# A change to a kernel

A Trainium2 kernel in raw Bass. Each change is traced through the code before it is run; then its result is given, and at the end why.

## The reference

~~~python
import numpy as np
import jax
import jax.numpy as jnp
def _softmax(x, axis=-1):
    return jax.nn.softmax(x, axis=axis)
def _gelu(x):
    return jax.nn.gelu(x, approximate=True)
def _silu(x):
    return jax.nn.silu(x)
def _sigmoid(x):
    return jax.nn.sigmoid(x)
def _layernorm(x, axis=-1, eps=1e-05):
    m = jnp.mean(x, axis=axis, keepdims=True)
    v = jnp.var(x, axis=axis, keepdims=True)
    return (x - m) / jnp.sqrt(v + eps)
def _scatter_add(tgt, idx, src, axis=0):
    return tgt.at[idx].add(src)
def _segment_sum(src, seg, n):
    return jax.ops.segment_sum(src, seg, n)
kernel_name = 'mk_macaron_d1_jaxref_r4_4f53df'
def setup_inputs(seed: int=0):
    np.random.seed(seed)
    _w = jnp.asarray
    def _L0_attn_setup():
        import jax, jax.numpy as jnp
        import numpy as np
        B, S, D, H, R = (8, 256, 256, 8, 32)
        DH = D // H
        def _lowrank(xh, U, V, b):
            t = jnp.einsum('bshd,hrd->bshr', xh, V)
            return jnp.einsum('bshr,hdr->bshd', t, U) + b
        key = jax.random.key(seed)
        ks = jax.random.split(key, 10)
        p = lambda k, shape: jax.random.normal(k, shape, dtype=jnp.float32) * 0.02
        return {'x': jax.random.normal(ks[0], (B, S, D), dtype=jnp.float32), 'Uq': p(ks[1], (H, DH, R)), 'Vq': p(ks[2], (H, R, DH)), 'bq': p(ks[3], (H, DH)), 'Uk': p(ks[4], (H, DH, R)), 'Vk': p(ks[5], (H, R, DH)), 'bk': p(ks[6], (H, DH)), 'Uv': p(ks[7], (H, DH, R)), 'Vv': p(ks[8], (H, R, DH)), 'bv': p(ks[9], (H, DH))}
    _L0_attn_in = _L0_attn_setup()
    def _L0_ffn_setup():
        import math
        import jax, jax.numpy as jnp
        import numpy as np
        B, T, D = (4, 1024, 256)
        H = 16
        HD = D // H
        CAP = int(1024 * 0.125)
        DFF = int(D * 4 * 2 / 3)
        EPS = 1e-06
        def rmsnorm(x, g):
            return x * jax.lax.rsqrt(jnp.mean(x * x, axis=-1, keepdims=True) + EPS) * g
        key = jax.random.key(seed)
        ks = jax.random.split(key, 9)
        s = lambda k, shape: jax.random.normal(k, shape, jnp.float32) * 0.02
        return {'x': jax.random.normal(ks[0], (B, T, D), jnp.float32), 'w_router': s(ks[1], (D,)), 'W_qkv': s(ks[2], (3 * D, D)), 'W_out': s(ks[3], (D, D)), 'g1': jnp.ones((D,), jnp.float32), 'g2': jnp.ones((D,), jnp.float32), 'W1': s(ks[4], (DFF, D)), 'W2': s(ks[5], (DFF, D)), 'W3': s(ks[6], (D, DFF))}
    _L0_ffn_in = _L0_ffn_setup()
    _d = {'L0_attn_x': _L0_attn_in['x'], 'L0_attn_Uq': _L0_attn_in['Uq'], 'L0_attn_Vq': _L0_attn_in['Vq'], 'L0_attn_bq': _L0_attn_in['bq'], 'L0_attn_Uk': _L0_attn_in['Uk'], 'L0_attn_Vk': _L0_attn_in['Vk'], 'L0_attn_bk': _L0_attn_in['bk'], 'L0_attn_Uv': _L0_attn_in['Uv'], 'L0_attn_Vv': _L0_attn_in['Vv'], 'L0_attn_bv': _L0_attn_in['bv'], 'L0_ffn_w_router': _L0_ffn_in['w_router'], 'L0_ffn_W_qkv': _L0_ffn_in['W_qkv'], 'L0_ffn_W_out': _L0_ffn_in['W_out'], 'L0_ffn_g1': _L0_ffn_in['g1'], 'L0_ffn_g2': _L0_ffn_in['g2'], 'L0_ffn_W1': _L0_ffn_in['W1'], 'L0_ffn_W2': _L0_ffn_in['W2'], 'L0_ffn_W3': _L0_ffn_in['W3']}
    _x0 = _d['L0_attn_x']
    _d['L0_attn_x'] = jax.random.normal(jax.random.fold_in(jax.random.key(seed), 1), (8, 2048, 256), dtype=_x0.dtype)
    del _x0
    return _d
def reference(L0_attn_x, L0_attn_Uq, L0_attn_Vq, L0_attn_bq, L0_attn_Uk, L0_attn_Vk, L0_attn_bk, L0_attn_Uv, L0_attn_Vv, L0_attn_bv, L0_ffn_w_router, L0_ffn_W_qkv, L0_ffn_W_out, L0_ffn_g1, L0_ffn_g2, L0_ffn_W1, L0_ffn_W2, L0_ffn_W3):
    def _L0_attn_ref(x, Uq, Vq, bq, Uk, Vk, bk, Uv, Vv, bv):
        import jax, jax.numpy as jnp
        import numpy as np
        B, S, D, H, R = (8, 256, 256, 8, 32)
        DH = D // H
        def _lowrank(xh, U, V, b):
            t = jnp.einsum('bshd,hrd->bshr', xh, V)
            return jnp.einsum('bshr,hdr->bshd', t, U) + b
        b_, s_, _ = x.shape
        xh = x.reshape(b_, s_, H, DH)
        q = _lowrank(xh, Uq, Vq, bq)
        k = _lowrank(xh, Uk, Vk, bk)
        v = _lowrank(xh, Uv, Vv, bv)
        scores = jnp.einsum('bqhd,bkhd->bhqk', q, k) / DH ** 0.5
        attn = jax.nn.softmax(scores, axis=-1)
        out = jnp.einsum('bhqk,bkhd->bqhd', attn, v)
        return out.reshape(b_, s_, D)
    def _L0_ffn_ref(x, w_router, W_qkv, W_out, g1, g2, W1, W2, W3):
        import math
        import jax, jax.numpy as jnp
        import numpy as np
        B, T, D = (4, 1024, 256)
        H = 16
        HD = D // H
        CAP = int(1024 * 0.125)
        DFF = int(D * 4 * 2 / 3)
        EPS = 1e-06
        def rmsnorm(x, g):
            return x * jax.lax.rsqrt(jnp.mean(x * x, axis=-1, keepdims=True) + EPS) * g
        Bq, Tq, Dq = x.shape
        scores = x @ w_router
        _, idx = jax.lax.top_k(scores, CAP)
        x_sel = jnp.take_along_axis(x, idx[:, :, None], axis=1)
        h = rmsnorm(x_sel, g1)
        qkv = (h @ W_qkv.T).reshape(Bq, CAP, 3, H, HD)
        q, k, v = jnp.moveaxis(qkv, 2, 0)
        att = jnp.einsum('bqhd,bkhd->bhqk', q, k) / math.sqrt(HD)
        mask = jnp.triu(jnp.ones((CAP, CAP), bool), 1)
        att = jnp.where(mask, -jnp.inf, att)
        att = jax.nn.softmax(att, axis=-1)
        o = jnp.einsum('bhqk,bkhd->bqhd', att, v).reshape(Bq, CAP, Dq)
        x_attn = o @ W_out.T
        h2 = rmsnorm(x_sel + x_attn, g2)
        x_ff = jax.nn.silu(h2 @ W1.T) * (h2 @ W2.T) @ W3.T
        x_proc = x_sel + x_attn + x_ff
        out = x.at[jnp.arange(Bq)[:, None], idx].set(x_proc)
        return out
    x = L0_attn_x
    x = x + 0.5 * _L0_ffn_ref(_layernorm(x, axis=-1), L0_ffn_w_router, L0_ffn_W_qkv, L0_ffn_W_out, L0_ffn_g1, L0_ffn_g2, L0_ffn_W1, L0_ffn_W2, L0_ffn_W3)
    x = x + _L0_attn_ref(_layernorm(x, axis=-1), L0_attn_Uq, L0_attn_Vq, L0_attn_bq, L0_attn_Uk, L0_attn_Vk, L0_attn_bk, L0_attn_Uv, L0_attn_Vv, L0_attn_bv)
    x = x + 0.5 * _L0_ffn_ref(_layernorm(x, axis=-1), L0_ffn_w_router, L0_ffn_W_qkv, L0_ffn_W_out, L0_ffn_g1, L0_ffn_g2, L0_ffn_W1, L0_ffn_W2, L0_ffn_W3)
    return x
_drawn_inputs = setup_inputs
def setup_inputs(seed=0):
    import zlib
    import numpy as np
    out = dict(_drawn_inputs(seed))
    spreads = {'L0_ffn_g1': (1.0, 0.6), 'L0_ffn_g2': (1.0, 0.6)}
    factors = {'L0_attn_Uq': 8.0,
     'L0_attn_Vq': 8.0,
     'L0_attn_bq': 8.0,
     'L0_attn_Uk': 8.0,
     'L0_attn_Vk': 8.0,
     'L0_attn_Uv': 8.0,
     'L0_attn_Vv': 8.0,
     'L0_attn_bv': 4.111,
     'L0_ffn_w_router': 8.0,
     'L0_ffn_W_qkv': 8.0,
     'L0_ffn_W_out': 8.0,
     'L0_ffn_W1': 8.0,
     'L0_ffn_W2': 8.0,
     'L0_ffn_W3': 8.0}
    for name, (base, spread) in spreads.items():
        noise = np.random.default_rng([zlib.crc32(name.encode()), seed]).standard_normal(out[name].shape)
        drawn = base * np.exp(spread * noise) if base else spread * noise
        out[name] = jnp.asarray(drawn.astype(out[name].dtype))
    for name, factor in factors.items():
        out[name] = (out[name] * factor).astype(out[name].dtype)
    return out
~~~

## The kernel

This version passes the check below. Parts that the changes do not touch are left out, as marked.

~~~python
from contextlib import ExitStack, contextmanager
import concourse.bass as bass
from concourse import mybir
P = 128
F32 = mybir.dt.float32
F32R = mybir.dt.float32r
U32 = mybir.dt.uint32
I32 = mybir.dt.int32
ALU = mybir.AluOpType
ACT = mybir.ActivationFunctionType
AX = mybir.AxisListType
B, S, D = 8, 2048, 256
T = S // P
H, DH = 8, 32
HG = P // DH
NG = H // HG
CAP = 128
# ... lines 18 to 38 left out
def score_pass(nc, tag, x, add, w_router, y, scores):
    adding = add is not None
    with ExitStack() as ctx:
        used = ctx.enter_context(cleared_semaphores(nc))
        def sb(name, shape, dt=F32):
            return ctx.enter_context(nc.sbuf_tensor(f"{tag}_{name}", shape, dt))
        def sem(name):
            handle = nc.alloc_semaphore(f"{tag}_{name}")
# ... lines 47 to 49 left out
        ab = sb("add", [P, 2, T, D]) if adding else None
# ... lines 51 to 80 left out
        def _(sp):
# ... lines 82 to 97 left out
        def _(pool):
# ... lines 99 to 112 left out
        def _(dve):
# ... lines 114 to 154 left out
        def _(act):
# ... lines 156 to 176 left out
        def _(pe):
# ... lines 178 to 180 left out
def pick_tokens(nc, tag, scores, picked):
    with ExitStack() as ctx:
        used = ctx.enter_context(cleared_semaphores(nc))
        def sb(name, shape, dt=F32):
            return ctx.enter_context(nc.sbuf_tensor(f"{tag}_{name}", shape, dt))
        def sem(name):
            handle = nc.alloc_semaphore(f"{tag}_{name}")
# ... lines 188 to 191 left out
        index = sb("index", [B, CAP], U32)
# ... lines 193 to 206 left out
        def _(sp):
            sp.dma_start(sc[:], scores.rearrange("(b t) p -> b (t p)", b=B)).then_inc(loaded, 16)
        @block.gpsimd
        def _(pool):
# ... lines 211 to 217 left out
        def _(dve):
            own = Chain(dve, own_done)
            dve.wait_ge(loaded, 16)
            for r in range(CAP // 8):
                eight = slice(8 * r, 8 * r + 8)
                own.step(nc.vector.max(top[:, eight], sc[:]))
                own.step(nc.vector.max_index(index[:, eight], top[:, eight], sc[:]))
                if r < CAP // 8 - 1:
                    own.step(nc.vector.match_replace(sc[:], top[:, eight], sc[:], LOWEST))
            nc.vector.tensor_copy(indexf[:], index[:]).then_inc(indices_done, 1)
# ... lines 228 to 232 left out
        def _(pe):
# ... lines 234 to 236 left out
def routed_ffn(nc, tag, x, add, picked, w_qkvT, w_outT, g1, g2, w1T, w2T, w3T, y):
    adding = add is not None
    NB = 4
    ROUNDS = B // NB
    NC = D // P
    PAIRS = P // (2 * FD)
    GH = P // FD
    with ExitStack() as ctx:
        used = ctx.enter_context(cleared_semaphores(nc))
        def sb(name, shape, dt=F32):
            return ctx.enter_context(nc.sbuf_tensor(f"{tag}_{name}", shape, dt))
        def sem(name):
            handle = nc.alloc_semaphore(f"{tag}_{name}")
            used.append(handle)
            return handle
        wqkv = sb("wqkv", [P, NC, 3 * D])
        wout = sb("wout", [P, NC, D])
        w1 = sb("w1", [P, NC, DFF])
        w2 = sb("w2", [P, NC, DFF])
        w3 = sb("w3", [P, DFF_TILES, D])
        gain = sb("gain", [P, 2, NC])
# ... lines 258 to 271 left out
        hT = sb("hT", [P, NC, NB, P])
        qT = sb("qT", [P, NC, NB, P])
        v = sb("v", [P, NB, D])
        kspread = sb("kspread", [P, NB, NC, GH, P])
# ... lines 276 to 279 left out
        odd = sb("odd", [P, 2, NC, P])
        oT = sb("oT", [P, NC, NB, P])
# ... lines 282 to 314 left out
        exp_done = sem("exp_done")
# ... lines 316 to 352 left out
        def _(sp):
# ... lines 354 to 365 left out
        def _(pool):
# ... lines 367 to 378 left out
            with pool.Fori(0, ROUNDS) as i:
# ... lines 380 to 385 left out
                for s in range(NB):
                    index = chosen[:, s:s + 1]
                    nc.gpsimd.indirect_dma_start(
                        out=xs[:, s, :], out_offset=None, in_=x,
                        in_offset=bass.IndirectOffsetOnAxis(ap=index, axis=0)).then_inc(x_in[s], 16)
                    if adding:
                        nc.gpsimd.indirect_dma_start(
                            out=ads[:, s, :], out_offset=None, in_=add,
                            in_offset=bass.IndirectOffsetOnAxis(ap=index, axis=0)).then_inc(x_in[s], 16)
# ... lines 395 to 412 left out
                for s in range(NB):
                    pool.wait_ge(row_done, at(s))
                    pool.sem_inc(scatter_turn, 1)
                    index = chosen[:, s:s + 1]
                    nc.gpsimd.indirect_dma_start(
                        out=y, out_offset=bass.IndirectOffsetOnAxis(ap=index, axis=0), in_=row[:, s, :],
# ... lines 419 to 421 left out
        def _(dve):
# ... lines 423 to 427 left out
            with dve.Fori(0, ROUNDS) as i:
# ... lines 429 to 463 left out
                for s in range(NB):
                    for g in range(NC):
# ... lines 466 to 478 left out
                for s in range(NB):
                    dve.wait_ge(exp_done, at(s))
                    own.step(nc.vector.reduce_sum(rowsum[:, s], att[:, s], AX.X))
                    nc.vector.reciprocal(rowsum[:, s], rowsum[:, s]).then_inc(recip_done, 1)
                for s in range(NB):
                    o = ps[:, BANK_O + s % 2, :].rearrange("p (g two t) -> p two g t", g=NC, two=2)
# ... lines 485 to 525 left out
        def _(act):
            act.wait_ge(weights_in, WEIGHTS)
            with act.Fori(0, ROUNDS) as i:
# ... lines 529 to 543 left out
                for g in range(NC):
# ... lines 545 to 547 left out
                for g in range(NC):
# ... lines 549 to 552 left out
                for s in range(NB):
                    act.wait_ge(shifted_done, at(s))
                    nc.scalar.activation(att[:, s], att[:, s], ACT.Exp, scale=float(FD) ** -0.5).then_inc(exp_done, 1)
# ... lines 556 to 569 left out
                for g in range(NC):
# ... lines 571 to 595 left out
        def _(pe):
            pe.wait_ge(weights_in, WEIGHTS)
            pe.wait_ge(consts, 6)
            with pe.Fori(0, ROUNDS) as i:
                def at(s):
                    return i * NB + s + 1
                for s in range(NB):
# ... lines 603 to 605 left out
                    for g in range(NC):
# ... lines 607 to 609 left out
                pe.wait_ge(hT_done, i * NC + NC)
                for s in range(NB):
                    for c in range(NC):
                        last = nc.tensor.matmul(ps[:, BANK_V + s // 2, (s % 2) * D:(s % 2 + 1) * D], hT[:, c, s, :],
                                                wqkv[:, c, 2 * D:3 * D], start=(c == 0), stop=(c == NC - 1))
                last.then_inc(v_done, 1)
                for which, bank in ((1, BANK_K), (0, BANK_Q)):
                    for g in range(NC):
                        for c in range(NC):
                            last = nc.tensor.matmul(ps[:, bank + g, :], wqkv[:, c, which * D + g * P:which * D + (g + 1) * P],
                                                    hT[:, c].rearrange("p s t -> p (s t)"), start=(c == 0),
                                                    stop=(c == NC - 1))
                last.then_inc(qk_done, 1)
                pe.wait_ge(qT_copied, i * NC + NC)
# ... lines 624 to 655 left out
                for s in range(NB):
                    pe.wait_ge(oT_done, at(s))
                    for c in range(NC):
                        last = nc.tensor.matmul(ps[:, BANK_W + s, 0:D], oT[:, c, s, :],
                                                wout[:, c, :], start=(c == 0), stop=(c == NC - 1))
                    last.then_inc(proj_done, 1)
                for s in range(NB):
                    pe.wait_ge(h2_done, at(s))
                    for g in range(NC):
# ... lines 665 to 667 left out
                pe.wait_ge(h2T_done, i * NC + NC)
                def up(s):
# ... lines 670 to 672 left out
                    for w, bank in ((w1, u), (w2, u + 2)):
                        for n in range(2):
                            for c in range(NC):
                                last = nc.tensor.matmul(ps[:, bank + n, 0:DFF_HALF], hT[:, c, s, :],
                                                        w[:, c, n * DFF_HALF:(n + 1) * DFF_HALF], start=(c == 0),
                                                        stop=(c == NC - 1))
# ... lines 679 to 700 left out
def project(nc, tag, x, lowrank, biases, v_bias, qk, v_dram):
    with ExitStack() as ctx:
        used = ctx.enter_context(cleared_semaphores(nc))
        def sb(name, shape, dt=F32):
            return ctx.enter_context(nc.sbuf_tensor(f"{tag}_{name}", shape, dt))
        def sem(name):
            handle = nc.alloc_semaphore(f"{tag}_{name}")
# ... lines 708 to 754 left out
        def _(pool):
# ... lines 756 to 760 left out
        def _(sp):
            sp.wait_ge(zeroed, 2)
            for n, (u, vt) in enumerate(lowrank):
# ... lines 764 to 797 left out
        def _(dve):
# ... lines 799 to 849 left out
        def _(act):
# ... lines 851 to 875 left out
        def _(pe):
# ... lines 877 to 891 left out
                                pe.wait_ge(xh_done, b * T + n * TQ + TQ)
                            for g in range(NG):
                                last = nc.tensor.transpose(pT[:, g, t * P:(t + 1) * P],
                                                           xb[:, k, n * TQ + t, g * P:(g + 1) * P], ident[:])
                        last.then_inc(turned, 1)
                    turn(0)
                    for n in range(NQ):
                        at = b * NQ + n
                        pe.wait_ge(xT_copied, at * NG + NG)
                        if n + 1 < NQ:
                            turn(n + 1)
                        for m in range(2 * NG):
                            pe.wait_ge(lo_done, (at - 1) * 4 + m + 1) if n > 0 else pe.wait_ge(lo_done, at * 4)
                            nc.tensor.matmul(pqk[:, m, :], w[:, m // NG, m % NG, :], xT[:, n % 2, m % NG, :],
                                             start=True, stop=True).then_inc(qk_done, 1)
                        pe.wait_ge(v_copied, at * 2)
                        for t in range(TQ):
                            for g in range(NG):
                                last = nc.tensor.matmul(pv[:, t // 2, (t % 2) * D + g * P:(t % 2) * D + (g + 1) * P],
                                                        xT[:, n % 2, g, t * P:(t + 1) * P], w[:, 2, g, :],
                                                        start=True, stop=True)
                        last.then_inc(v_done, 1)
def attend(nc, tag, qk, v_dram, out):
    UQ = 512
    NU = S // UQ
    NC = S // P
    QT = UQ // P
# ... lines 919 to 925 stand in the diff
    pool_chunks = [c for c in range(NC) if SUMMED_BY[c] == "P"]
    dve_chunks = [c for c in range(NC) if SUMMED_BY[c] == "D"]
    raw_chunks = [c for c in range(NC) if SUMMED_BY[c] == "R"]
    SCALE = float(DH) ** -0.5
    with ExitStack() as ctx:
        used = ctx.enter_context(cleared_semaphores(nc))
        def sb(name, shape, dt=F32):
            return ctx.enter_context(nc.sbuf_tensor(f"{tag}_{name}", shape, dt))
        def psum(name, shape):
            return ctx.enter_context(nc.psum_tensor(f"{tag}_{name}", shape, F32))
        def sem(name):
            handle = nc.alloc_semaphore(f"{tag}_{name}")
            used.append(handle)
            return handle
        qs = sb("qs", [STACK + 1, NQB, HG, UQ], F32R)
        ks = sb("ks", [STACK + 1, NG, HG, S], F32R)
        v = sb("v", [P, NG, NC, P])
        probs = sb("probs", [P, RING, UQ])
        pool_sum = sb("pool_sum", [P, 2, HG, UQ])
        dve_sum = sb("dve_sum", [P, 2, HG, UQ])
        part_max = sb("part_max", [P, HG, QT, 2])
        neg_max = sb("neg_max", [P, HG, QT])
        max_row = sb("max_row", [QT, HG, P], F32R)
        ones = sb("ones", [P, P])
        ident = sb("ident", [P, P])
        oT = sb("oT", [P, UQ])
        zT = sb("zT", [P, UQ])
        rz = sb("rz", [P, QT, HG])
        o = sb("o", [P, 2, QT, HG, DH])
        ps_max = psum("ps_max", [P, 2, 2, 512])
        ps_s = psum("ps_s", [P, 2, UQ])
        ps_acc = psum("ps_acc", [P, UQ])
        ps_misc = psum("ps_misc", [P, 512])
        load_turn = sem("load_turn")
        consts = sem("consts")
        ones_row = sem("ones_row")
        q_in = [sem(f"q_in{n}") for n in range(NQB)]
        k_in = [sem(f"k_in{n}") for n in range(NG)]
        v_in = [sem(f"v_in{n}") for n in range(NG)]
        max_scores = sem("max_scores")
        part_max_done = sem("part_max_done")
        neg_max_done = sem("neg_max_done")
        max_turned = sem("max_turned")
        max_row_done = sem("max_row_done")
        max_in = [sem(f"max_in{h}") for h in range(HG)]
        scores = sem("scores")
        exp_done = sem("exp_done")
        pv_done = sem("pv_done")
        pool_added = sem("pool_added")
        dve_added = sem("dve_added")
        z_done = sem("z_done")
        oT_done = sem("oT_done")
        zT_done = sem("zT_done")
        z_turned = sem("z_turned")
        rz_done = sem("rz_done")
        o_turned = sem("o_turned")
        o_done = sem("o_done")
        o_out = [sem(f"o_out{n}") for n in range(2)]
        adds_pool = (len(pool_chunks) - 1) * HG
        adds_dve = (len(dve_chunks) - 1) * HG
        block = ctx.enter_context(nc.Block())
        @block.sync
        def _(sp):
            def load_q(b, un):
                g, u, k = un // NU, un % NU, un % NQB
                src = qk[bass.ds(b, 1)].rearrange("a part g (h d) s -> part g d (a h) s", h=HG)
                cols = slice(u * UQ, (u + 1) * UQ)
                for r, part in enumerate((0, 1, 0)):
                    sp.dma_start(qs[r * DH:(r + 1) * DH, k].bitcast(F32), src[part, g, :, :, cols]
                                 ).then_inc(q_in[k], 16)
            def load_kv(b, g):
                src = qk[bass.ds(b, 1)].rearrange("a part g (h d) s -> part g d (a h) s", h=HG)
                for r, part in enumerate((0, 0, 1)):
                    sp.dma_start(ks[r * DH:(r + 1) * DH, g].bitcast(F32), src[part, NG + g]).then_inc(k_in[g], 16)
                sp.dma_start(v[:, g], v_dram[bass.ds(b * S, S), g * P:(g + 1) * P]
                             .rearrange("(c p) d -> p c d", p=P)).then_inc(v_in[g], 16)
            def max_rows(b, un):
                n = b * BU + un + 1
                for h in range(HG):
                    sp.wait_ge(max_row_done, n * HG + h + 1)
                    sp.dma_start(qs[STACK:STACK + 1, (un + 1) % NQB, h, :].bitcast(F32)
                                 .rearrange("a (t q) -> a t q", t=QT),
                                 max_row[:, h, :].bitcast(F32)).then_inc(max_in[h], 16)
            load_q(0, 0)
            load_kv(0, 0)
            load_q(0, 1)
            load_kv(0, 1)
            load_q(0, 2)
            max_rows(0, -1)
            def batch(b, after):
                for un in range(BU):
                    sp.wait_ge(scores, (b * BU + un) * TILES)
                    sp.sem_inc(load_turn, 1)
                    ahead = un + 3
                    load_q(b if ahead < BU else after, ahead % BU)
                    if un == NU:
                        sp.wait_ge(pv_done, (b * BU + un) * TILES)
                        sp.sem_inc(load_turn, 1)
                        load_kv(after, 0)
                    max_rows(b, un)
                sp.wait_ge(pv_done, (b + 1) * BU * TILES)
                sp.sem_inc(load_turn, 1)
                load_kv(after, 1)
            with sp.Fori(0, B - 1) as b:
                batch(b, b + 1)
            batch(B - 1, 0)
            for k in range(NQB):
                units = [u for u in range(B * BU + 3) if u % NQB == k]
                sp.wait_ge(q_in[k], len(units) * 48)
            for g in range(NG):
                sp.wait_ge(k_in[g], (B + 1) * 48)
                sp.wait_ge(v_in[g], (B + 1) * 16)
            for h in range(HG):
                sp.wait_ge(max_in[h], (B * BU + 1) * 16)
        @block.gpsimd
        def _(pool):
            nc.gpsimd.memset(ones[:], 1.0).then_inc(consts, 1)
            pool.wait_ge(consts, 1)
            nc.gpsimd.affine_select(out=ident[:], in_=ones[:], compare_op=ALU.is_equal, fill=0.0, base=0,
                                    pattern=[[-1, P]], channel_multiplier=1).then_inc(consts, 1)
            with pool.Fori(0, B) as b:
                for un in range(BU):
                    unit = b * BU + un
                    acc = pool_sum[:, un % 2]
                    for n, c in enumerate(pool_chunks[1:]):
                        for h in range(HG):
                            j = c * HG + h
                            pool.wait_ge(exp_done, unit * TILES + j + 1)
                            if n == 0:
                                if un >= 2:
                                    pool.wait_ge(z_done, unit - 1)
                                else:
                                    pool.wait_ge(z_done, b * BU)
                                first = probs[:, (pool_chunks[0] * HG + h) % RING]
                            else:
                                pool.wait_ge(pool_added, unit * adds_pool + (n - 1) * HG + h + 1)
                                first = acc[:, h]
                            nc.gpsimd.tensor_tensor(acc[:, h], first, probs[:, j % RING], ALU.add
                                                    ).then_inc(pool_added, 1)
        @block.vector
        def _(dve):
            nc.vector.memset(ks[STACK:STACK + 1].bitcast(F32), 1.0).then_inc(ones_row, 1)
            def part_max_of(unit, m):
                h, t, half = m // (2 * QT), m // 2 % QT, m % 2
                if m % (2 * QT) == 0:
                    dve.wait_ge(neg_max_done, (unit - 1) * HG + h + 1) if not isinstance(unit, int) or unit > 0 else None
                dve.wait_ge(max_scores, (unit * TILES // 2 if isinstance(unit, int) else unit * (TILES // 2)) + m + 1)
                nc.vector.reduce_max(part_max[:, h, t, half:half + 1], ps_max[:, m % 2], AX.XY
                                     ).then_inc(part_max_done, 1)
                if m % (2 * QT) == 2 * QT - 1:
                    dve.wait_ge(part_max_done, unit * (TILES // 2) + m + 1)
                    if not isinstance(unit, int) or unit > 0:
                        dve.wait_ge(max_turned, (unit - 1) * HG + h + 1)
                    nc.vector.tensor_reduce(neg_max[:, h], part_max[:, h], AX.X, ALU.max, negate=True
                                            ).then_inc(neg_max_done, 1)
            for m in range(TILES // 2):
                part_max_of(0, m)
            for m in range(LEAD // 2):
                part_max_of(1, m)
            with dve.Fori(0, B) as b:
                for un in range(BU):
                    unit = b * BU + un
                    def add(c, h):
                        j = c * HG + h
                        acc = dve_sum[:, un % 2, h]
                        dve.wait_ge(exp_done, unit * TILES + j + 1)
                        k = dve_chunks.index(c) - 1
                        if k == 0:
                            if un >= 2:
                                dve.wait_ge(z_done, unit - 1)
                            else:
                                dve.wait_ge(z_done, b * BU)
                            first = probs[:, (dve_chunks[0] * HG + h) % RING]
                        else:
                            dve.wait_ge(dve_added, unit * adds_dve + (k - 1) * HG + h + 1)
                            first = acc
                        nc.vector.tensor_tensor(acc, first, probs[:, j % RING], ALU.add).then_inc(dve_added, 1)
                    def invert(prev):
                        dve.wait_ge(z_turned, prev + 1)
                        dve.wait_ge(o_done, prev)
                        nc.vector.reciprocal(rz[:], ps_misc[:].rearrange("p (t h d) -> p t h d", t=QT, h=HG)[:, :, :, 0]
                                             ).then_inc(rz_done, 1)
                    def normalize(prev, k):
                        dve.wait_ge(rz_done, prev + 1)
                        dve.wait_ge(o_turned, prev + 1)
                        if k >= 2:
                            dve.wait_ge(o_out[k % 2], b * BU * 8 + (k // 2) * 16)
                        else:
                            dve.wait_ge(o_out[k % 2], b * BU * 8)
                        nc.vector.tensor_tensor(
                            o[:, k % 2], ps_misc[:].rearrange("p (t h d) -> p t h d", t=QT, h=HG),
                            rz[:].unsqueeze(3).to_broadcast([P, QT, HG, DH]), ALU.mult).then_inc(o_done, 1)
                    for j in range(TILES):
                        if j % 2 == 1:
                            m = (j + LEAD) // 2
                            if m < TILES // 2:
                                part_max_of(unit + 1, m)
                            else:
                                part_max_of(unit + 2, m - TILES // 2)
                        if un > 0 and j == CLOSE_AT + 5:
                            invert(unit - 1)
                        if un > 0 and j == CLOSE_AT + 9:
                            normalize(unit - 1, un - 1)
                        c, h = divmod(j - 4, HG)
                        if c in dve_chunks[1:]:
                            add(c, h)
                    for j in range(TILES, TILES + 4):
                        c, h = divmod(j - 4, HG)
                        if c in dve_chunks[1:]:
                            add(c, h)
                invert(b * BU + BU - 1)
                normalize(b * BU + BU - 1, BU - 1)
        @block.scalar
        def _(act):
            def row_of_max(unit, h):
                act.wait_ge(max_turned, unit * HG + h + 1)
                act.wait_ge(max_in[h], unit * 16)
                nc.scalar.copy(max_row[:, h, :], ps_misc[0:QT, 0:P]).then_inc(max_row_done, 1)
            for h in range(HG):
                row_of_max(0, h)
            with act.Fori(0, B) as b:
                for un in range(BU):
                    unit = b * BU + un
                    def free(j):
                        act.wait_ge(pv_done, unit * TILES + j - RING + 1)
                        c, h = divmod(j - RING, HG)
                        before = 1 if c < 0 else 0
                        c %= NC
                        if c in pool_chunks:
                            n = max(pool_chunks.index(c), 1)
                            act.wait_ge(pool_added, (unit - before) * adds_pool + (n - 1) * HG + h + 1)
                        elif c in dve_chunks:
                            n = max(dve_chunks.index(c), 1)
                            act.wait_ge(dve_added, (unit - before) * adds_dve + (n - 1) * HG + h + 1)
                        else:
                            act.wait_ge(z_done, unit + 1 - before)
                    def copy_acc(n):
                        act.wait_ge(pv_done, n * TILES)
                        act.wait_ge(o_turned, n - 1)
                        nc.scalar.copy(oT[:], ps_acc[:]).then_inc(oT_done, 1)
                    def copy_z(n):
                        act.wait_ge(z_done, n)
                        act.wait_ge(z_turned, n - 1)
                        nc.scalar.copy(zT[:], ps_misc[:]).then_inc(zT_done, 1)
                    def store(n, k):
                        g, u = k // NU, k % NU
                        act.wait_ge(o_done, n)
                        act.dma_start(out[bass.ds(b * S + u * UQ, UQ), g * P:(g + 1) * P]
                                      .rearrange("(t p) c -> p t c", p=P),
                                      o[:, k % 2].rearrange("p t h d -> p t (h d)")).then_inc(o_out[k % 2], 16)
                    for j in range(TILES):
                        act.wait_ge(scores, unit * TILES + j + 1)
                        if un > 0 or j >= RING:
                            free(j)
                        elif j == 0:
                            act.wait_ge(z_done, unit)
                        nc.scalar.activation(probs[:, j % RING], ps_s[:, j % 2], ACT.Exp, scale=SCALE
                                             ).then_inc(exp_done, 1)
                        if un > 0:
                            if j == PV_LAG:
                                copy_acc(unit)
                            if j == CLOSE_AT + 2:
                                copy_z(unit)
                            if j == CLOSE_AT + 14:
                                store(unit, un - 1)
                        if j in MAX_AT:
                            row_of_max(unit + 1, MAX_AT.index(j))
                copy_acc(b * BU + BU)
                copy_z(b * BU + BU)
                store(b * BU + BU, BU - 1)
            for k in range(2):
                act.wait_ge(o_out[k], B * BU // 2 * 16)
        @block.tensor
        def _(pe):
            def score_for_max(unit, un, m):
                h, t, c = m // (4 * QT), m // 4 % QT, m % 4
                g = un % BU // NU
                if m % 2 == 0:
                    p = unit * (TILES // 2) + m // 2
# ... lines 1205 to 1210 left out
            def turn_max(unit, h, first=False):
                pe.wait_ge(neg_max_done, unit * HG + h + 1)
                nc.tensor.transpose(ps_misc[0:QT, 0:P], neg_max[:, h], ident[:]).then_inc(max_turned, 1)
            pe.wait_ge(consts, 2)
            pe.wait_ge(ones_row, 1)
            pe.wait_ge(q_in[0], 48)
            pe.wait_ge(k_in[0], 48)
            for m in range(TILES):
                score_for_max(0, 0, m)
            pe.wait_ge(q_in[1], 48)
            for h in range(HG):
                if h > 0:
                    pe.wait_ge(max_row_done, h)
                turn_max(0, h)
            for m in range(LEAD):
                score_for_max(1, 1, m)
            with pe.Fori(0, B) as b:
                for un in range(BU):
                    unit = b * BU + un
                    g, u = un // NU, un % NU
                    def pv(n, k, j):
                        c, h = divmod(j, HG)
                        pe.wait_ge(exp_done, n * TILES + j + 1)
                        if j == 0:
                            pe.wait_ge(oT_done, n)
                        nc.tensor.matmul(ps_acc[h * DH:(h + 1) * DH, :], v[:, k // NU, c, h * DH:(h + 1) * DH],
                                         probs[:, j % RING], start=(c == 0), stop=(c == NC - 1)).then_inc(pv_done, 1)
                    def sum_keys(n, k):
                        pe.wait_ge(pool_added, n * adds_pool + adds_pool)
                        pe.wait_ge(dve_added, n * adds_dve + adds_dve)
                        parts = [pool_sum[:, k % 2], dve_sum[:, k % 2]]
                        count = len(parts) + len(raw_chunks)
                        for i in range(count):
                            for h in range(HG):
                                if i < len(parts):
                                    src = parts[i][:, h]
                                else:
                                    src = probs[:, (raw_chunks[i - len(parts)] * HG + h) % RING]
                                last = nc.tensor.matmul(ps_misc[h * DH:(h + 1) * DH, :], ones[:, 0:DH], src,
                                                        start=(i == 0), stop=(i == count - 1))
                        last.then_inc(z_done, 1)
                    def turn_z(n):
                        pe.wait_ge(zT_done, n)
                        for t in range(QT):
                            last = nc.tensor.transpose(ps_misc[:, t * P:(t + 1) * P], zT[:, t * P:(t + 1) * P], ident[:])
                        last.then_inc(z_turned, 1)
                    def turn_o(n):
                        pe.wait_ge(rz_done, n)
                        pe.wait_ge(oT_done, n)
                        for t in range(QT):
                            last = nc.tensor.transpose(ps_misc[:, t * P:(t + 1) * P], oT[:, t * P:(t + 1) * P], ident[:])
                        last.then_inc(o_turned, 1)
                    if u == 0:
                        pe.wait_ge(v_in[g], b * 16 + 16)
                    pvs = []
                    for j in range(TILES):
                        c, h = divmod(j, HG)
                        if j < HG:
                            pe.wait_ge(max_in[h], unit * 16 + 16)
                        pe.wait_ge(exp_done, unit * TILES + j - 1) if j > 1 or un > 0 else pe.wait_ge(exp_done, unit * TILES)
                        nc.tensor.matmul(ps_s[:, j % 2], ks[:, g, h, c * P:(c + 1) * P], qs[:, un % NQB, h, :],
                                         start=True, stop=True).then_inc(scores, 1)
                        m = j + LEAD
                        if m == TILES:
                            k2 = (un + 2) % NQB
                            n2 = un + 2
                            pe.wait_ge(q_in[k2], (b * (BU // NQB) + n2 // NQB + 1) * 48)
                            if n2 % NU == 0:
                                pe.wait_ge(k_in[n2 // NU % NG], (b + n2 // BU + 1) * 48)
                        if m < TILES:
                            score_for_max(unit + 1, un + 1, m)
                        else:
                            score_for_max(unit + 2, un + 2, m - TILES)
                        if j >= PV_LAG:
                            pv(unit, un, j - PV_LAG)
                        elif un > 0:
                            pv(unit - 1, un - 1, TILES - PV_LAG + j)
                        if un > 0:
                            if j == CLOSE_AT:
                                pe.wait_ge(max_row_done, unit * HG + HG)
                                sum_keys(unit - 1, un - 1)
                            if j == CLOSE_AT + 4:
                                turn_z(unit)
                            if j == CLOSE_AT + 7:
                                turn_o(unit)
                        if j in MAX_AT:
                            i = MAX_AT.index(j)
                            if i == 0:
                                pe.wait_ge(o_done, unit)
                            else:
                                pe.wait_ge(max_row_done, (unit + 1) * HG + i)
                            turn_max(unit + 1, i)
                for j in range(TILES - PV_LAG, TILES):
                    pv(b * BU + BU - 1, BU - 1, j)
                pe.wait_ge(max_row_done, (b * BU + BU) * HG + HG)
# ... lines 1306 to 1313 stand in the diff
    after_ffn = nc.dram_tensor("after_ffn", [B * S, D], F32).ap()
    attention = nc.dram_tensor("attention", [B * S, D], F32).ap()
    scores = nc.dram_tensor("router_scores", [P, P], F32).ap()
    qk = nc.dram_tensor("qk_parts", [B, 2, 2 * NG, P, S], F32).ap()
    v_dram = nc.dram_tensor("v_tokens", [B * S, D], F32).ap()
    ffn_weights = (w_qkvT, w_outT, g1, g2, w1T, w2T, w3T)
    with nc.sbuf_tensor("picked", [P, B], U32) as picked:
        score_pass(nc, "s1", x, None, w_router, after_ffn, scores)
        pick_tokens(nc, "t1", scores, picked[:])
        routed_ffn(nc, "f1", x, None, picked[:], *ffn_weights, after_ffn)
        project(nc, "pr", after_ffn, [(qU, qVt), (kU, kVt), (vU, vVt)], [qb, kb], vb, qk, v_dram)
        attend(nc, "at", qk, v_dram, attention)
        score_pass(nc, "s2", after_ffn, attention, w_router, out, scores)
        pick_tokens(nc, "t2", scores, picked[:])
        routed_ffn(nc, "f2", after_ffn, attention, picked[:], *ffn_weights, out)
def kernel(L0_attn_x, L0_attn_Uq, L0_attn_Vq, L0_attn_bq, L0_attn_Uk, L0_attn_Vk, L0_attn_bk, L0_attn_Uv, L0_attn_Vv,
           L0_attn_bv, L0_ffn_w_router, L0_ffn_W_qkv, L0_ffn_W_out, L0_ffn_g1, L0_ffn_g2, L0_ffn_W1, L0_ffn_W2,
           L0_ffn_W3):
    import numpy as np
    import concourse.bacc as bacc
    from concourse.bass_utils import run_bass_kernel_spmd
    def columns(a):
        return np.ascontiguousarray(np.asarray(a).reshape(-1, P).T)
    def turned(a):
        return np.ascontiguousarray(np.swapaxes(np.asarray(a), -1, -2))
    arrays = {
        "x": np.ascontiguousarray(np.asarray(L0_attn_x).reshape(B * S, D)),
# ... lines 1341 to 1350 left out
    args = [nc.dram_tensor(f"in_{n}", a.shape, mybir.dt.from_np(a.dtype), kind="ExternalInput").ap()
            for n, a in arrays.items()]
    out = nc.dram_tensor("out", [B * S, D], F32, kind="ExternalOutput").ap()
    macaron_block(nc, *args, out)
    result = run_bass_kernel_spmd(nc, [{f"in_{n}": a for n, a in arrays.items()}], core_ids=[0])
    return result.results[0]["out"].reshape(B, S, D)
~~~

## The check

Each version is built for the chip and then run in the instruction-level simulator with its race detector on. The run must end, and the outputs must be finite and agree with the reference within bounds. A version can fail by a data race, a semaphore race, a deadlock, NaN or inf, wrong values, a read of memory that it has not written, or a refusal by the build. The simulator fills memory that was never written with NaN and refuses most reads of bytes that still belong to an earlier tile. The race detector takes semaphore waits and drains, with what follows from them, as order. Queue order serves between TensorE's matmuls and transposes, except in the row-tile case below; on another engine it does not order a compute instruction's write after an earlier compute instruction's read, whatever the distance. It also counts as data races, when nothing orders them, two engines on one PSUM bank and 32-partition quadrant, reads included; two matmuls from different row tiles of one tiling mode into one bank and quadrant; and two Pool instructions in which different Q7 cores both read or both write the same 16 partitions, the cores being counted from each operand's start partition. A wait on an engine's compute instruction covers its earlier compute instructions. Most reads of SBUF or PSUM bytes last written under another tensor's name are refused, padding included.

## Change 1, to the kernel above

~~~diff
--- before.py
+++ after.py
@@ -919,7 +919,7 @@
     TILES = NC * HG
     BU = NG * NU
     STACK = 3 * DH
-    RING = 4 * HG
+    RING = 5 * HG
     PV_LAG = 6
     LEAD = 4 * NC // HG
     NQB = 4
@@ -1306,8 +1306,8 @@
                 sum_keys(b * BU + BU - 1, BU - 1)
                 turn_z(b * BU + BU)
                 turn_o(b * BU + BU)
-SUMMED_BY = "PPDPPDPPPDPPPPDR"
-CLOSE_AT = 10
+SUMMED_BY = "PDPPDPPDPPDPDPRR"
+CLOSE_AT = 8
 MAX_AT = (26, 30, 36, 54)
 def macaron_block(nc, x, qU, qVt, qb, kU, kVt, kb, vU, vVt, vb, w_router, w_qkvT, w_outT, g1, g2, w1T, w2T, w3T,
                   out):
~~~

### Trace

1. Hunks, in order. `RING = 4 * HG` becomes `5 * HG`: 16 slots become 20 in `probs`, touching every `% RING` and `free(j)`. `SUMMED_BY` changes the pool, dve and raw chunk lists and the values of `pool_added` and `dve_added`. `CLOSE_AT` 10 becomes 8, which moves `sum_keys`, `copy_z`, `turn_z`, `invert`, `turn_o`, `normalize` and `store`.

2. Constants: HG=4, NC=16, TILES=64, BU=8, LEAD=16, PV_LAG=6. Pool chunks are 0,2,3,5,6,8,9,11,13 (`adds_pool`=32), dve chunks 1,4,7,10,12 (`adds_dve`=16), raw chunks 14,15.

3. Space in `attend`, bytes per partition: qs 32768, ks 65536, v 16384, probs 40960, the two sums 32768, oT and zT 4096, o 4096, max_row 2048, ones and ident 1024, the small ones 256, picked 32. The total is 199968, against about 212992 usable, so it fits.

4. Does the ring hold the first operand of each sum long enough? Dve chunk 1 (tiles 4..7) is read by the add of chunk 4 (tiles 16..19). Slot 4 is refilled at j=24, where `free(24)` gives c=1, n=1 and waits `dve_added` for that add. Tile 16 precedes tile 24, so the wait can be met. Pool chunk 0 is read with chunk 2, and `free(20)` waits for that add. Both hold inside a unit.

5. Now a unit boundary. Slots come from `j % RING` with j restarting at 0, and 64 % 20 = 4. Tiles 44..59 of a unit sit in slots 4..19, and tiles 60..63 in slots 0..3. The next unit's tile 0 goes to slot 0. Its last occupant is tile 60, not tile 44. `free(0)` waits `pv_done` ≥ unit*64 - 19, which is tile 44, and chunk (-5)%16=11, pool. Nothing there waits for tile 60.

6. Is tile 60 consumed earlier by another route? On PE, `pv(unit - 1, un - 1, TILES - PV_LAG + j)` reaches tile 60 at j=2. Before it in the same trip comes the score matmul, behind `pe.wait_ge(exp_done, unit * TILES + j - 1)` = unit*64+1. That count is reached only once the new unit's tile 0 has been exponentiated into slot 0. So for un>0 the overwrite always precedes the read. Tile 61 at j=3 waits unit*64+2, tile 62 at j=4 waits +3, tile 63 at j=5 waits +4: each finds its slot refilled.

7. Is this a race? The new write is followed by its `exp_done` increment, then the PE wait, then the read, so write and read are ordered. The two writes are ordered too: scores for j=0 wait unit*64-1, which covers tile 60, and tile 3's score waits unit*64+2, which covers tile 63. The read of slots 0..3 by `pv` is followed by the next writes at j=20..23, where `free` waits `pv_done` for tiles 0..3 of the new unit, issued later. Order is complete; the content is wrong.

8. `sum_keys` at j=8 reads raw chunk 15 as `(15*4+h) % 20` = 0..3, again the new unit's tiles 0..3, ordered by `exp_done`. It precedes the j=20 write because the `scores` increment for j=20 comes from a later matmul. Chunk 14 in slots 16..19 is intact until j=16, and `free(12)` waits `z_done` ≥ unit.

9. Other readers across the boundary: slot 4 held tile 44 (pool chunk 11), covered by `free(0)`; slot 8 held tile 48 (dve chunk 12), covered by `free(4)`; slot 12 held tile 52 (pool chunk 13), covered by `free(8)`. No Pool or Vector read touches chunk 15. At un=0, `act.wait_ge(z_done, unit)` follows the drained `pv` calls, so the last unit of each batch is right.

10. Does CLOSE_AT=8 stall or clash in `ps_misc`? PE closes at 8, `copy_z` follows exp 10, `turn_z` is at 12, `invert` at 13, `turn_o` at 15, `normalize` at 17, `store` at 22, and `turn_max` at 26 waits `o_done`. The act wait at j=12 on `z_done` needs only PE's j=8. `copy_acc` at 6 needs pv 63, issued at PE j=5. No cycle appears.

11. Size of the damage: in seven of eight units per batch, keys 1920..2047 are weighted by the next unit's probabilities for keys 0..127, in numerator and denominator alike. The values stay finite. The attention output shifts for most tokens, `score_pass` "s2" feeds on it, and neighbouring router scores can swap in the top 128, changing chosen rows and the causal order. That enlarges the error well past rounding.

12. Weighed: step 6 is certain on every schedule and leaves no unordered pair, no hang and no NaN. The forecast is finite wrong values.

Verdict before the run: it gives wrong values (chance of passing: 3 in 100).

### Result

The version gave wrong values.

~~~text
output 0 (8, 2048, 256): relative error 2.570e-01 (under 2e-2 is asked for); farthest at (2, 155, 186): 100.15633392333984 for 0.9599829316139221
~~~

## Trying a fix

Steps 5 and 6 found it: relative error 2.570e-01 in output 0 follows from `RING = 5 * HG`, since TILES=64 is no multiple of 20 while `j % RING` restarts each unit. The repair can carry slot numbering across a batch's units, matching the predecessors that `free(j)` awaits.

~~~diff
--- before.py
+++ after.py
@@ -928,4 +928,6 @@
     raw_chunks = [c for c in range(NC) if SUMMED_BY[c] == "R"]
     SCALE = float(DH) ** -0.5
+    def slot(un, j):
+        return (un * TILES + j) % RING
     with ExitStack() as ctx:
         used = ctx.enter_context(cleared_semaphores(nc))
@@ -1057,9 +1059,9 @@
                                 else:
                                     pool.wait_ge(z_done, b * BU)
-                                first = probs[:, (pool_chunks[0] * HG + h) % RING]
+                                first = probs[:, slot(un, pool_chunks[0] * HG + h)]
                             else:
                                 pool.wait_ge(pool_added, unit * adds_pool + (n - 1) * HG + h + 1)
                                 first = acc[:, h]
-                            nc.gpsimd.tensor_tensor(acc[:, h], first, probs[:, j % RING], ALU.add
+                            nc.gpsimd.tensor_tensor(acc[:, h], first, probs[:, slot(un, j)], ALU.add
                                                     ).then_inc(pool_added, 1)
         @block.vector
@@ -1096,9 +1098,9 @@
                             else:
                                 dve.wait_ge(z_done, b * BU)
-                            first = probs[:, (dve_chunks[0] * HG + h) % RING]
+                            first = probs[:, slot(un, dve_chunks[0] * HG + h)]
                         else:
                             dve.wait_ge(dve_added, unit * adds_dve + (k - 1) * HG + h + 1)
                             first = acc
-                        nc.vector.tensor_tensor(acc, first, probs[:, j % RING], ALU.add).then_inc(dve_added, 1)
+                        nc.vector.tensor_tensor(acc, first, probs[:, slot(un, j)], ALU.add).then_inc(dve_added, 1)
                     def invert(prev):
                         dve.wait_ge(z_turned, prev + 1)
@@ -1180,5 +1182,5 @@
                         elif j == 0:
                             act.wait_ge(z_done, unit)
-                        nc.scalar.activation(probs[:, j % RING], ps_s[:, j % 2], ACT.Exp, scale=SCALE
+                        nc.scalar.activation(probs[:, slot(un, j)], ps_s[:, j % 2], ACT.Exp, scale=SCALE
                                              ).then_inc(exp_done, 1)
                         if un > 0:
@@ -1235,5 +1237,5 @@
                             pe.wait_ge(oT_done, n)
                         nc.tensor.matmul(ps_acc[h * DH:(h + 1) * DH, :], v[:, k // NU, c, h * DH:(h + 1) * DH],
-                                         probs[:, j % RING], start=(c == 0), stop=(c == NC - 1)).then_inc(pv_done, 1)
+                                         probs[:, slot(k, j)], start=(c == 0), stop=(c == NC - 1)).then_inc(pv_done, 1)
                     def sum_keys(n, k):
                         pe.wait_ge(pool_added, n * adds_pool + adds_pool)
@@ -1246,5 +1248,5 @@
                                     src = parts[i][:, h]
                                 else:
-                                    src = probs[:, (raw_chunks[i - len(parts)] * HG + h) % RING]
+                                    src = probs[:, slot(k, raw_chunks[i - len(parts)] * HG + h)]
                                 last = nc.tensor.matmul(ps_misc[h * DH:(h + 1) * DH, :], ones[:, 0:DH], src,
                                                         start=(i == 0), stop=(i == count - 1))
~~~

Within a batch every slot's previous tile is now exactly 20 tiles back, which `free(j)` already awaits. Tiles 56 to 63 survive until j=12 to 19, after `sum_keys` at j=8. A batch may restart at slot 0 because `z_done` covers the drained last unit. Space and all semaphore counts stay unchanged. The remaining risk is a hidden ordering fault from CLOSE_AT=8 or the new chunk lists, though their waits trace through without a cycle. Chance of passing: 91 in 100.

The patched version passed the check.

The run confirms that the unit-crossing slot numbering gives values within bounds with no reported race or hang; the patched version was not run on a chip. The patch cures the fault: `probs[:, slot(un, j)]` and its readers now match the tile that `free(j)` awaits. It keeps all 20 slots, `SUMMED_BY` and `CLOSE_AT = 8`, and adds no wait. No hunk was tested alone.

## Why change 1 failed

The rule comes from the code: `free(j)` waits for the tile RING places back, so slot numbering must run on across a unit boundary within a batch, or RING must divide TILES when `j % RING` restarts. Before the change 16 divided 64: tile 60 sat in slot 12, and tile 12's `free` came after its uses. A chip would be harmed too, since the waits themselves force the overwrite before the read.

The trace in hindsight. The forecast was right. Steps 5 and 6 decided it and hold. Recounted and agreeing: 199968 bytes, 32 and 16 adds per unit, seven of eight units per batch spoiled. The result confirms finite values without a race or a hang. It fits step 11's account of changed picks but does not prove it. The smaller CLOSE_AT raised no reported fault, and it stands in the patched version, which passed. Nothing decisive rested on left-out lines.

To carry over. When a ring's depth changes and its slot index restarts every trip, check that the depth divides the trip's tile count. If it does not, compare the slot's true last occupant with the tile that the free-wait names across the boundary.
